# A change to a kernel

A Trainium2 kernel in raw Bass. Each change is traced through the code before it is run; then its result is given, and at the end why.

## The inputs

From the reference program:

~~~python
kernel_name = 'mk_adj_resnorm_d1_adj_512_f7b6cd'
_drawn_inputs = setup_inputs
def setup_inputs(seed: int = 0):
    np.random.seed(seed)
    _w = jnp.asarray
    def _rec_inputs():
        import jax
        import jax.numpy as jnp
        _gk = jax.random.key(seed)
        x = 7.34e-05 + 1 * jax.random.normal(jax.random.fold_in(_gk, 1), (16, 1024, 512), jnp.float32)
        _a = jax.random.bernoulli(jax.random.fold_in(_gk, 2), 0.03125, (1024, 1024))
        _a = jnp.logical_or(_a, jnp.swapaxes(_a, -1, -2))
        _a = jnp.logical_or(_a, jnp.eye(1024, dtype=bool))
        _af = _a.astype(jnp.float32)
        adj = _af
        return x, adj
    x, adj = _rec_inputs()
    def _L0_gnn_setup():
        import jax, jax.numpy as jnp
        import numpy as np
        B, N, D, H = (16, 1025, 512, 8)
        LN_EPS = 1e-05
        def _make_mask(key, n):
            n_proto = n - 1
            adj = jax.random.bernoulli(key, 0.03, (n_proto, n_proto)).astype(jnp.float32)
            adj = jnp.clip(adj + adj.T + jnp.eye(n_proto, dtype=jnp.float32), 0.0, 1.0)
            mask = jnp.zeros((n, n), dtype=jnp.float32)
            mask = mask.at[0, :].set(1.0).at[:, 0].set(1.0)
            mask = mask.at[1:, 1:].set(adj)
            return mask
        key = jax.random.key(seed)
        ks = jax.random.split(key, 7)
        s = 1.0 / np.sqrt(D)
        return {'x': jax.random.normal(ks[0], (B, N, D), dtype=jnp.float32), 'w_qkv': jax.random.uniform(ks[1], (D, 3 * D), dtype=jnp.float32, minval=-s, maxval=s), 'w_proj': jax.random.uniform(ks[2], (D, D), dtype=jnp.float32, minval=-s, maxval=s), 'b_proj': jnp.zeros((D,), dtype=jnp.float32), 'ln_gamma': jnp.ones((D,), dtype=jnp.float32), 'ln_beta': jnp.zeros((D,), dtype=jnp.float32), 'attn_mask': _make_mask(ks[3], N)}
    _L0_gnn_all = _L0_gnn_setup()
    _L0_gnn_in = {k: v for k, v in _L0_gnn_all.items() if k in ('w_qkv', 'w_proj', 'b_proj', 'ln_gamma', 'ln_beta', )}
    del _L0_gnn_all
    return {
        "x": x,
        "adj": adj,
        "L0_gnn_w_qkv": _L0_gnn_in["w_qkv"],
        "L0_gnn_w_proj": _L0_gnn_in["w_proj"],
        "L0_gnn_b_proj": _L0_gnn_in["b_proj"],
        "L0_gnn_ln_gamma": _L0_gnn_in["ln_gamma"],
        "L0_gnn_ln_beta": _L0_gnn_in["ln_beta"],
    }
def setup_inputs(seed=0):
    import zlib
    import numpy as np
    out = dict(_drawn_inputs(seed))
    spreads = {'L0_gnn_b_proj': (0.0, 0.1), 'L0_gnn_ln_gamma': (1.0, 0.2), 'L0_gnn_ln_beta': (0.0, 0.1)}
    factors = {}
    for name, (base, spread) in spreads.items():
        noise = np.random.default_rng([zlib.crc32(name.encode()), seed]).standard_normal(out[name].shape)
        drawn = base * np.exp(spread * noise) if base else spread * noise
        out[name] = jnp.asarray(drawn.astype(out[name].dtype))
    for name, factor in factors.items():
        out[name] = (out[name] * factor).astype(out[name].dtype)
    return out
~~~

## The kernel

This version passes the check below. Parts that the changes do not touch are left out, as marked.

~~~python
from contextlib import ExitStack
import concourse.bass as bass
from concourse import mybir
F32, F16, BF16 = mybir.dt.float32, mybir.dt.float16, mybir.dt.bfloat16
ALU = mybir.AluOpType
ACT = mybir.ActivationFunctionType
P = 128
B, N, D, H = 16, 1024, 512, 8
HD = D // H
T = N // P
KC = D // P
CH = 512
STEPS = 2 * H
SLOTS = T
UNITS = STEPS * SLOTS
LAG = 3
VECTOR_MASKS = (1, 3, 5, 7)
POOL_LOWS = (0, 2, 3, 4, 6, 7)
VECTOR_LOWS = tuple(j for j in range(SLOTS) if j not in POOL_LOWS)
VW = HD + 1 + HD
VP = VW + 1
WSCALE = 256.0
UNSCALE = 1.0 / WSCALE
SCALE = HD ** -0.5
NEG = -1.0e30
EPS = 1e-5
NXT, CUR, PRV = "next", "current", "previous"
TURNS = {
    0: [("QK", 5, CUR), ("QK", 6, CUR), ("OT", 6, PRV), ("OT", 7, PRV)],
    1: [("QK", 7, CUR), ("PJ", 0, PRV)],
    2: [("PJ", 1, PRV), ("QK", 8, CUR)],
    3: [("PJ", 2, PRV), ("QK", 9, CUR)],
    4: [("PJ", 3, PRV), ("QK", 10, CUR)],
    5: [("PJ", 4, PRV), ("QK", 11, CUR)],
    6: [("PJ", 5, PRV), ("QK", 12, CUR)],
    7: [("PJ", 6, PRV), ("QK", 13, CUR)],
    8: [("PJ", 7, PRV), ("QK", 14, CUR), ("OT", 0, CUR), ("OT", 1, CUR)],
    9: [("QK", 15, CUR), ("OT", 2, CUR), ("OT", 3, CUR)],
    10: [("XT", t, NXT) for t in range(T)],
    11: [("QK", 0, NXT), ("QK", 1, NXT)],
    12: [("QK", 2, NXT), ("QK", 3, NXT)],
    13: [("OT", 4, CUR), ("OT", 5, CUR), ("V", 0, NXT), ("V", 1, NXT), ("V", 2, NXT)],
    14: [("V", 3, NXT), ("V", 4, NXT), ("V", 5, NXT)],
    15: [("V", 6, NXT), ("V", 7, NXT), ("QK", 4, NXT)],
}
STACK_AT = {0: [4], 1: [5, 6], 2: [7], 4: [8, 9], 5: [10], 6: [11], 8: [12, 13], 9: [14], 10: [15],
            12: [0, 1], 13: [2, 3]}
MATMULS = {"XT": KC, "OT": T // 2, "QK": 3 * KC, "V": 3 * KC, "PJ": 3 * KC}
def active(b, whose):
    if not isinstance(b, int):
        return True
    return {NXT: b < B - 1, CUR: 0 <= b < B, PRV: b >= 1}[whose]
def turn_numbers(b, vector_only):
    def listed(body):
        return [t for s in range(STEPS) for t in TURNS[s]
                if active(body, t[2]) and not (vector_only and t[0] == "PJ")]
    if isinstance(b, int):
        before = sum(len(listed(x)) for x in range(-1, b))
    else:
        full = len([t for s in range(STEPS) for t in TURNS[s] if not (vector_only and t[0] == "PJ")])
        before = b * full + (len(listed(-1)) + len(listed(0)) - full)
    return {t: (before, i) for i, t in enumerate(listed(b))}
def plus(pair, k):
    return pair[0] + (pair[1] + k)
def parity(b, turn):
    if isinstance(b, int):
        before, i = turn_numbers(b, False)[turn]
        return (before + i) % 2
    before, i = turn_numbers(1, False)[turn]
    return (before + i) % 2
def slot_items(b, s, j):
    items = [(t, i) for t in TURNS[s] for i in range(MATMULS[t[0]])]
    n = len(items)
    return [(t, i) for t, i in items[n * j // SLOTS:n * (j + 1) // SLOTS] if active(b, t[2])]
def turns_ending(b, s, j):
    return [t for t, i in slot_items(b, s, j) if i == MATMULS[t[0]] - 1]
def owner(b, whose):
    return {NXT: b + 1, CUR: b, PRV: b - 1}[whose]
def wait(eng, sem, value):
    if isinstance(value, int) and value <= 0:
        return
    eng.wait_ge(sem, value)
def wait_alone(eng, sem, value):
    wait(eng, sem, value)
    eng.nop(nofuse=True)
def attention_block(nc, x, adj, w_qkv, w_proj, b_proj, gamma, beta, out):
    x_tiles = x.rearrange("b (t p) d -> (b t) p d", p=P)
    out_tiles = out.rearrange("b (t p) d -> (b t) p d", p=P)
    with ExitStack() as ctx:
        def sb(name, shape, dt):
            return ctx.enter_context(nc.sbuf_tensor(name, shape, dt))
        def sem(name):
            return ctx.enter_context(nc.semaphore(name))
        def sems(name, n):
            return [sem(f"{name}{i}") for i in range(n)]
# ... lines 96 to 107 left out
        K_A, K_B, Q_A, Q_B = range(4)
# ... lines 109 to 114 left out
        ot_hi = sb("ot_hi", [P, KC, N], F16)
# ... lines 116 to 120 left out
        x_res = sb("x_res", [P, 2, D], F32)
        y = sb("y", [P, 2, D], F32)
        ln_o = sb("ln_o", [P, D], F32)
        stats = sb("stats", [P, 2, 6], F32)
        mv = sb("mv", [P, 2, 3], F32)
        norm = sb("norm", [P, 2, 2], F32)
        minus_half = sb("minus_half", [P, 1], F32)
        gamma_b = sb("gamma_b", [P, D], F32)
        beta_b = sb("beta_b", [P, D], F32)
        bias_b = sb("bias_b", [P, D], F32)
        ident = sb("ident", [P, P], F32)
        ident_bf = sb("ident_bf", [P, P], BF16)
        ident_h = sb("ident_h", [P, P], F16)
        staging = stack[:, :, :, :, :].rearrange("p a b c n -> p (a b c n)").bitcast(F32)
        w_in = staging[:, 0:KC * 3 * D].rearrange("p (k n) -> p k n", k=KC)
        wp_in = staging[:, 0:KC * D].rearrange("p (k n) -> p k n", k=KC)
        adj_in = staging[:, KC * 3 * D:KC * 3 * D + 2 * N].rearrange("p (a n) -> p a n", a=2)
        def pb(name):
            return ctx.enter_context(nc.psum_tensor(name, [P, CH], F32))
        st_bank = [pb(f"st_bank{i}") for i in range(2)]
        sm_both = ctx.enter_context(nc.psum_tensor("sm_both", [P, 2 * CH], F32))
        pv_bank = [pb(f"pv_bank{i}") for i in range(2)]
        side = [pb(f"side{i}") for i in range(2)]
        w_loaded, wp_loaded, const_loaded = sem("w_loaded"), sem("wp_loaded"), sem("const_loaded")
        adj_loaded = sems("adj_loaded", 2)
        ident_zero, ident_ready, constants_set = sem("ident_zero"), sem("ident_ready"), sem("constants_set")
        half_set = sem("half_set")
        w_hi_ready, w_ready = sem("w_hi_ready"), sem("w_ready")
        mask_q_ready, mask_t_ready, mask_k_ready = sem("mask_q_ready"), sem("mask_t_ready"), sem("mask_k_ready")
        x_loaded = sems("x_loaded", 4)
        k_in = sems("k_in", 2)
        q_in = [sems(f"q_in{i}_", 2) for i in range(2)]
        c_in = sems("c_in", 2)
        v_in = sems("v_in", 2)
        st_ready = sem("st_ready")
        exp16_done = sem("exp16_done")
        masked = sem("masked")
        lo_vector, lo_pool = sem("lo_vector"), sem("lo_pool")
        pv_done = sem("pv_done")
        o_done = sem("o_done")
        recip_done = sem("recip_done")
        sm_ready, max_done = sem("sm_ready"), sem("max_done")
        c_hi_done, c_done, ct_ready, c_row_ready = sem("c_hi_done"), sem("c_done"), sem("ct_ready"), sem("c_row_ready")
        side_ready, side_act, side_dve = sem("side_ready"), sem("side_act"), sem("side_dve")
        xr_loaded, stored = sems("xr_loaded", 2), sems("stored", 2)
        o_biased, xr_biased, sum1_done, ln_scaled, sum2_done = (
            sem("o_biased"), sem("xr_biased"), sem("sum1_done"), sem("ln_scaled"), sem("sum2_done"))
        stat_a, stat_b = sem("stat_a"), sem("stat_b")
        sigma_a, sigma_b = sem("sigma_a"), sem("sigma_b")
        norm_ready = sems("norm_ready", 2)
        ln_ready, out_ready = sem("ln_ready"), sem("out_ready")
        block = ctx.enter_context(nc.Block())
        def bodies(eng, body):
            body(-1)
            body(0)
            with eng.Fori(1, B - 1) as b:
                body(b)
            body(B - 1)
            body(B)
        def fills(batch, pair):
            return batch * 2 + (pair // 2 + 1)
        def max_target(b, s):
            return (b, s + 2) if s + 2 < STEPS else (b + 1, s + 2 - STEPS)
        def row_target(b, s):
            return (b, s + 1) if s + 1 < STEPS else (b + 1, 0)
        def is_batch(b):
            return not isinstance(b, int) or 0 <= b < B
        def unit_before(b, s, j, back):
            k = s * SLOTS + j - back
            return (b, k) if k >= 0 else (b - 1, k + UNITS)
        def pv_unit(b, s, j):
            return unit_before(b, s, j, LAG)
        def count_in(slots, batch, u):
            return (batch * STEPS + u // SLOTS) * len(slots) + sum(j <= u % SLOTS for j in slots)
        def wait_low(eng, batch, u):
            if not is_batch(batch):
                return
            if u % SLOTS in POOL_LOWS:
                eng.wait_ge(lo_pool, count_in(POOL_LOWS, batch, u))
            else:
                eng.wait_ge(lo_vector, count_in(VECTOR_LOWS, batch, u))
        @block.sync
        def _(sp):
            for kc in range(KC):
                sp.dma_start(w_in[:, kc, :], w_qkv[kc * P:(kc + 1) * P, :]).then_inc(w_loaded, 16)
            for t in range(T):
                if t >= 2:
                    sp.wait_ge(mask_q_ready, t - 1)
                sp.dma_start(adj_in[:, t % 2, :], adj[t * P:(t + 1) * P, :]).then_inc(adj_loaded[t % 2], 16)
            for dst, src in ((gamma_b, gamma), (beta_b, beta), (bias_b, b_proj)):
                sp.dma_start(dst[:, :], src.rearrange("(o n) -> o n", o=1).broadcast_to([P, D])).then_inc(const_loaded, 16)
            sp.wait_ge(w_ready, 2 * KC)
            for kc in range(KC):
                sp.dma_start(wp_in[:, kc, :], w_proj[kc * P:(kc + 1) * P, :]).then_inc(wp_loaded, 16)
            def fill_stack(b, s, g):
                whose = NXT if g < 5 and s >= 11 else CUR
                turn = ("QK", g, NXT if g < 5 else CUR)
                made_in = b - 1 if g == 4 else b
                if not active(b, whose):
                    return
                batch = owner(b, whose)
                pair, part = g // 4, g % 4
                sl = pair % 2
                wait_alone(sp, side_dve, plus(turn_numbers(made_in, True)[turn], 1))
                wait(sp, st_ready, batch * UNITS + 32 * (pair - 1))
                for ph in range(2):
                    rows = slice(ph * HD, (ph + 1) * HD)
# ... lines 228 to 235 left out
                    for what, row, src in moves:
                        sp.dma_start(stack[row:row + HD, sl, ph, what, cols], src).then_inc(done, 16)
            def load_x(b, t):
                if active(b, NXT):
                    if t >= 4:
                        wait_alone(sp, side_ready, plus(turn_numbers(b, False)[("XT", t - 4, NXT)], 1))
                    elif is_batch(b):
                        wait_alone(sp, side_ready, plus(turn_numbers(b - 1, False)[("XT", t + 4, NXT)], 1))
                    sp.dma_start(x_nat[:, t % 4, :], x_tiles[(b + 1) * T + t, :, :]).then_inc(x_loaded[t % 4], 16)
            def body(b):
                for s in range(STEPS):
# ... lines 247 to 259 left out
                    for j in range(SLOTS):
# ... lines 261 to 263 left out
                        if j == 4 and is_batch(tb):
                            h, qc = ts // 2, ts % 2
                            wait_alone(sp, c_row_ready, tb * STEPS + (ts + 1))
                            wait(sp, st_ready, tb * UNITS + (ts - 7) * SLOTS)
                            sp.dma_start(stack[HD:HD + 2, (h // 2) % 2, h % 2, Q_B, qc * CH:(qc + 1) * CH],
                                         c_row[:, ts % 2, :]).then_inc(c_in[ts % 2], 16)
                        if active(b, PRV):
                            n0 = b * T - T
                            t = s - 3
                            if j == 6 and 0 <= t < T:
                                wait_alone(sp, out_ready, n0 + (t + 1))
                                sp.dma_start(out_tiles[n0 + t, :, :], x_res[:, t % 2, :]).then_inc(stored[t % 2], 16)
                            t = s - 1
                            if j == 7 and 0 <= t < T:
                                if t >= 2:
                                    wait_alone(sp, stored[t % 2], b * 64 + (t // 2 * 16 - 64))
                                sp.dma_start(x_res[:, t % 2, :], x_tiles[n0 + t, :, :]).then_inc(xr_loaded[t % 2], 16)
            bodies(sp, body)
            for i in range(2):
                sp.wait_ge(stored[i], 16 * B * T // 2)
        @block.tensor
        def _(pe):
            pe.wait_ge(ident_ready, 3)
            for qt in range(T):
                pe.wait_ge(mask_q_ready, qt + 1)
                if qt >= 2:
                    pe.wait_ge(mask_k_ready, qt - 1)
                bank = st_bank[qt % 2][:, :].bitcast(BF16)
                for kt in range(T):
                    last = nc.tensor.transpose(bank[:, kt * P:(kt + 1) * P], mask_q[:, qt, kt * P:(kt + 1) * P],
                                               ident_bf[:, :])
                last.then_inc(mask_t_ready, 1)
            pe.wait_ge(mask_k_ready, T)
            pe.wait_ge(w_ready, 2 * KC + 2 * KC)
            pe.wait_ge(constants_set, 6)
            def side_matmul(b, turn, i):
                kind, idx, whose = turn
                bank = side[parity(b, turn)]
                batch = owner(b, whose)
                if i == 0:
                    number = turn_numbers(b, False)[turn]
                    wait(pe, side_act, plus(number, -1))
                    all_turns = list(turn_numbers(b, False))
                    at = all_turns.index(turn)
                    dve = turn_numbers(b, True)
                    before = len([t for t in all_turns[:at] if t[0] != "PJ"])
                    behind = 0 if at and all_turns[at - 1][0] == "PJ" else 1
                    base = next(iter(dve.values()))[0] if dve else 0
                    wait(pe, side_dve, base + (before - behind))
                k, part = i // 3, i % 3
                if kind == "XT":
                    if i == 0:
                        pe.wait_ge(x_loaded[idx % 4], batch * 32 + (idx // 4 + 1) * 16)
                    mm = nc.tensor.transpose(bank[:, i * P:(i + 1) * P], x_nat[:, idx % 4, i * P:(i + 1) * P], ident[:, :])
                elif kind == "OT":
                    pair, half = idx // 2, idx % 2
                    if i == 0:
                        pe.wait_ge(o_done, batch * STEPS + 4 * (pair + 1))
                    mm = nc.tensor.transpose(bank[:, i * P:(i + 1) * P], o_pair[:, pair % 2, half * 4 + i, :], ident[:, :])
                elif kind == "QK":
                    if i == 0 and idx == 0:
                        pe.wait_ge(side_dve, plus(turn_numbers(b, True)[("XT", T - 1, NXT)], 1))
                    g = idx % 4
                    col = (idx // 4) * P + (D if g < 2 else 0)
                    w = (w_hi, w_hi, w_lo)[part]
                    xt = (xt_hi, xt_lo, xt_hi)[part]
                    mm = nc.tensor.matmul(bank[:, :], w[:, k, col:col + P], xt[:, k, (g % 2) * CH:(g % 2 + 1) * CH],
                                          start=(i == 0), stop=(i == 3 * KC - 1))
                else:
                    if kind == "V":
                        rows, w, cols = (xt_hi, xt_lo, xt_hi)[part], (w_hi, w_hi, w_lo)[part], slice(2 * D, 3 * D)
                    else:
                        rows, w, cols = (ot_hi, ot_lo, ot_hi)[part], (wp_hi, wp_hi, wp_lo)[part], slice(0, D)
                        if i == 0 and idx == 0:
                            pe.wait_ge(side_dve, plus(turn_numbers(b, True)[("OT", 7, PRV)], 1))
                    mm = nc.tensor.matmul(bank[:, :], rows[:, k, idx * P:(idx + 1) * P], w[:, k, cols],
                                          start=(i == 0), stop=(i == 3 * KC - 1))
                if i == MATMULS[kind] - 1:
                    mm.then_inc(side_ready, 1)
            def scores_t(b, s, j):
                h, qc = s // 2, s % 2
                q = slice(qc * CH, (qc + 1) * CH)
                keys = slice(j * P, (j + 1) * P)
                st = stack[:, (h // 2) % 2, h % 2, :, :]
                if j == 0:
                    pe.wait_ge(c_in[s % 2], b * (16 * 8) + (s // 2 + 1) * 16)
                bank = st_bank[j % 2]
                wait(pe, exp16_done, b * UNITS + (s * SLOTS + j - 1))
                nc.tensor.matmul(bank[:, :], st[:, K_A, keys], st[:, Q_A, q], start=True, stop=False)
                mm = nc.tensor.matmul(bank[:, :], st[:, K_B, keys], st[:, Q_B, q], start=False,
                                      stop=j in VECTOR_MASKS)
                if j not in VECTOR_MASKS:
                    mm = nc.tensor.matmul(bank[:, :], ident_bf[:, :], mask_k[:, j, q], start=False, stop=True)
                mm.then_inc(st_ready, 1)
            def times_v(b, s, j):
                ub, u = pv_unit(b, s, j)
# ... lines 360 to 363 left out
                bank = pv_bank[us % 2]
                wait_low(pe, ub, u)
                if kt == 0:
                    wait(pe, o_done, ub * STEPS + (us - 1))
                    pe.wait_ge(c_row_ready, ub * STEPS + (us + 1))
                    if us == 0:
                        pe.wait_ge(side_dve, plus(turn_numbers(b - 1, True)[("V", T - 1, NXT)], 1))
                    if us in (2 * (H - 2), 2 * (H - 1)):
                        pe.wait_ge(v_in[h - (H - 2)], ub * 16 + 16)
# ... lines 373 to 399 left out
            def transpose_c(b, s):
                tb, ts = row_target(b, s)
                if not is_batch(tb):
                    return
                pe.wait_ge(c_done, tb * STEPS + (ts + 1))
                wait(pe, o_done, tb * STEPS + (ts - 1))
                nc.tensor.transpose(pv_bank[ts % 2][:, :].bitcast(F16)[0:8, 0:P], c_neg[:, ts % 2, :], ident_h[:, :]
                                    ).then_inc(ct_ready, 1)
# ... lines 408 to 423 left out
        def _(act):
            act.wait_ge(w_loaded, 16 * KC)
            for kc in range(KC):
                nc.scalar.activation(w_hi[:, kc, :], w_in[:, kc, :], ACT.Copy, scale=WSCALE).then_inc(w_hi_ready, 1)
            for qt in range(T):
                act.wait_ge(mask_t_ready, qt + 1)
                nc.scalar.activation(mask_k[:, :, qt * P:(qt + 1) * P],
                                     st_bank[qt % 2][:, :].bitcast(BF16).rearrange("p (k q) -> p k q", k=T),
                                     ACT.Copy).then_inc(mask_k_ready, 1)
            act.wait_ge(wp_loaded, 16 * KC)
            for kc in range(KC):
                nc.scalar.activation(wp_hi[:, kc, :], wp_in[:, kc, :], ACT.Copy, scale=WSCALE).then_inc(w_hi_ready, 1)
            act.wait_ge(ident_ready, 5)
            def side_out(b, turn):
                kind, idx, whose = turn
                batch = owner(b, whose)
                bank = side[parity(b, turn)]
                act.wait_ge(side_ready, plus(turn_numbers(b, False)[turn], 1))
                if kind == "XT":
                    nc.scalar.activation(xt_hi[:, :, idx * P:(idx + 1) * P], bank[:, :].rearrange("p (k q) -> p k q", k=KC),
                                         ACT.Copy).then_inc(side_act, 1)
                elif kind == "OT":
                    nc.scalar.activation(ot_hi[:, idx // 2, (idx % 2) * CH:(idx % 2 + 1) * CH], bank[:, :],
                                         ACT.Copy).then_inc(side_act, 1)
                elif kind == "QK":
                    pair, part = idx // 4, idx % 4
                    sl = (pair + 1) % 2
                    filled = batch * 2 + (pair - 1) // 2 + 1 if pair else batch * 2
                    if part < 2:
                        wait(act, k_in[sl], filled * 192)
                    else:
                        wait(act, q_in[sl][part % 2], filled * 96)
                    nc.scalar.activation(qk_hi[:, idx % 4, :], bank[:, :], ACT.Copy, scale=UNSCALE).then_inc(side_act, 1)
                elif kind == "V":
                    heads = bank[:, :].rearrange("p (h d) -> p h d", h=H)
                    if idx == 0:
                        wait(act, pv_done, b * UNITS + (H - 2) * 2 * SLOTS)
                        for hh in range(2):
                            wait(act, v_in[hh], batch * 16)
                    nc.scalar.activation(v_live[:, 0:H - 2, idx, 0:HD], heads[:, 0:H - 2, :], ACT.Copy, scale=UNSCALE)
                    nc.scalar.activation(v_next[:, :, idx, 0:HD], heads[:, H - 2:H, :], ACT.Copy, scale=UNSCALE
                                         ).then_inc(side_act, 1)
                else:
                    if idx >= 2:
                        act.wait_ge(sum1_done, batch * T + (idx - 1))
                        act.wait_ge(ln_ready, batch * T + (idx - 1))
                    nc.scalar.activation(y[:, idx % 2, :], bank[:, :], ACT.Copy, scale=UNSCALE).then_inc(side_act, 1)
            def body(b):
                for s in range(STEPS):
                    for j in range(SLOTS):
                        if active(b, CUR):
                            u = s * SLOTS + j
                            if j in VECTOR_MASKS:
                                act.wait_ge(masked, count_in(VECTOR_MASKS, b, u))
                            else:
                                act.wait_ge(st_ready, b * UNITS + (u + 1))
                            wait_low(act, *unit_before(b, s, j, 4))
                            nc.scalar.activation(p32[:, u % 4, :], st_bank[j % 2][:, :], ACT.Exp, scale=SCALE)
                            wait(act, pv_done, b * UNITS + (u - 3))
                            nc.scalar.activation(p_hi[:, u % 4, :], st_bank[j % 2][:, :], ACT.Exp, scale=SCALE
                                                 ).then_inc(exp16_done, 1)
                        for turn in turns_ending(b, s, j):
                            side_out(b, turn)
                        tb, ts = row_target(b, s)
                        if j == 4 and is_batch(tb):
                            act.wait_ge(ct_ready, tb * STEPS + (ts + 1))
                            wait(act, c_in[ts % 2], tb * (16 * 8) + (ts // 2) * 16)
                            nc.scalar.activation(c_row[:, ts % 2, :], pv_bank[ts % 2][:, :].bitcast(F16)[0:8, 0:P],
                                                 ACT.Copy).then_inc(c_row_ready, 1)
                        if active(b, PRV):
                            n0 = b * T - T
                            t = s - 2
                            if j == 7 and 0 <= t < T:
                                act.wait_ge(norm_ready[0], n0 + (t + 1))
                                if t:
                                    act.wait_ge(sum2_done, n0 + t)
                                nc.scalar.activation(ln_o[:, :], y[:, t % 2, :], ACT.Identity, bias=norm[:, 0, 1:2],
                                                     scale=norm[:, 0, 0:1]).then_inc(ln_ready, 1)
                            t = s - 3
                            if j == 5 and 0 <= t < T:
                                act.wait_ge(norm_ready[1], n0 + (t + 1))
                                nc.scalar.activation(x_res[:, t % 2, :], x_res[:, t % 2, :], ACT.Identity,
                                                     bias=norm[:, 1, 1:2], scale=norm[:, 1, 0:1]).then_inc(out_ready, 1)
            bodies(act, body)
        @block.vector
        def _(dve):
            for t in range(T):
                dve.wait_ge(adj_loaded[t % 2], 16 * (t // 2 + 1))
                nc.vector.tensor_scalar(mask_q[:, t, :], adj_in[:, t % 2, :], 0.0, NEG, ALU.is_equal, ALU.mult
                                        ).then_inc(mask_q_ready, 1)
            for kc in range(KC):
                dve.wait_ge(w_hi_ready, kc + 1)
                nc.vector.scalar_tensor_tensor(w_lo[:, kc, :], w_in[:, kc, :], WSCALE, w_hi[:, kc, :],
                                               ALU.mult, ALU.subtract).then_inc(w_ready, 2)
            for kc in range(KC):
                dve.wait_ge(w_hi_ready, KC + kc + 1)
                nc.vector.scalar_tensor_tensor(wp_lo[:, kc, :], wp_in[:, kc, :], WSCALE, wp_hi[:, kc, :],
                                               ALU.mult, ALU.subtract).then_inc(w_ready, 2)
            dve.wait_ge(w_ready, 4 * KC)
            dve.wait_ge(mask_q_ready, T)
            for sl in range(2):
                nc.vector.memset(stack[HD:P, sl, :, K_B:K_B + 1, :], 0.0).then_inc(constants_set, 1)
                nc.vector.memset(stack[HD:P, sl, :, Q_B:Q_B + 1, :], 0.0).then_inc(constants_set, 1)
            dve.wait_ge(constants_set, 4)
            for sl in range(2):
                nc.vector.memset(stack[HD:HD + 2, sl, :, K_B:K_B + 1, :], 1.0).then_inc(constants_set, 1)
            def side_out(b, turn):
                kind, idx, whose = turn
                if kind == "PJ":
                    return
                bank = side[parity(b, turn)]
                dve.wait_ge(side_act, plus(turn_numbers(b, False)[turn], 1))
                if kind == "XT":
                    at = slice(idx * P, (idx + 1) * P)
                    nc.vector.tensor_tensor(xt_lo[:, :, at], bank[:, :].rearrange("p (k q) -> p k q", k=KC),
                                            xt_hi[:, :, at], ALU.subtract).then_inc(side_dve, 1)
                elif kind == "OT":
                    at = slice((idx % 2) * CH, (idx % 2 + 1) * CH)
                    nc.vector.tensor_tensor(ot_lo[:, idx // 2, at], bank[:, :], ot_hi[:, idx // 2, at],
                                            ALU.subtract).then_inc(side_dve, 1)
                elif kind == "QK":
                    nc.vector.scalar_tensor_tensor(qk_lo[:, idx % 4, :], bank[:, :], UNSCALE, qk_hi[:, idx % 4, :],
                                                   ALU.mult, ALU.subtract).then_inc(side_dve, 1)
                else:
                    heads = bank[:, :].rearrange("p (h d) -> p h d", h=H)
                    nc.vector.scalar_tensor_tensor(v_live[:, 0:H - 2, idx, HD + 1:VW], heads[:, 0:H - 2, :], UNSCALE,
                                                   v_live[:, 0:H - 2, idx, 0:HD], ALU.mult, ALU.subtract)
                    nc.vector.scalar_tensor_tensor(v_next[:, :, idx, HD + 1:VW], heads[:, H - 2:H, :], UNSCALE,
                                                   v_next[:, :, idx, 0:HD], ALU.mult, ALU.subtract
                                                   ).then_inc(side_dve, 1)
            def negate_c(b, s):
                tb, ts = row_target(b, s)
                if not is_batch(tb):
                    return
                m = ts % 2
                dve.wait_ge(max_done, tb * (STEPS * 4) + (ts + 1) * 4)
                wait(dve, c_row_ready, tb * STEPS + (ts - 1))
                nc.vector.tensor_scalar(c_neg[:, m, 0:4], c_max[:, m, :], -1.0, None, ALU.mult).then_inc(c_hi_done, 1)
                dve.wait_ge(c_hi_done, tb * STEPS + (ts + 1))
                nc.vector.scalar_tensor_tensor(c_neg[:, m, 4:8], c_max[:, m, :], -1.0, c_neg[:, m, 0:4],
                                               ALU.mult, ALU.subtract).then_inc(c_done, 1)
            def take_max(b, s, j):
                tb, ts = max_target(b, s)
                if not is_batch(tb):
                    return
                tile = j // 2
                qt = (ts % 2) * 4 + tile
                if tile == 0:
                    wait(dve, c_done, tb * STEPS + (ts - 1))
                wait_alone(dve, sm_ready, tb * (STEPS * 4) + (ts * 4 + tile + 1))
                nc.vector.tensor_tensor_reduce(out=sm_both[:, :], in0=sm_both[:, :], in1=mask_q[:, qt, :], scale=1.0,
                                               scalar=-3.0e38, op0=ALU.add, op1=ALU.max,
                                               accum_out=c_max[:, ts % 2, tile:tile + 1]).then_inc(max_done, 1)
# ... lines 577 to 598 left out
            def norm_stats(which, src, done, scaled, n, part):
                if part == 0:
                    nc.vector.bn_stats(stats[:, which, :], src).then_inc(done, 1)
                elif part == 1:
                    wait_alone(dve, done, n * 3 + 1)
                    nc.vector.bn_aggr(mv[:, which, 0:2], stats[:, which, :]).then_inc(done, 1)
                elif part == 2:
                    dve.wait_ge(done, n * 3 + 2)
                    nc.vector.tensor_scalar(mv[:, which, 2:3], mv[:, which, 1:2], EPS, None, ALU.add).then_inc(done, 1)
                elif part == 4:
                    dve.wait_ge(scaled, n + 1)
                    nc.vector.tensor_scalar(norm[:, which, 1:2], mv[:, which, 0:1], norm[:, which, 0:1], -1.0,
                                            ALU.mult, ALU.mult).then_inc(norm_ready[which], 1)
            def body(b):
                for s in range(STEPS):
                    for j in range(SLOTS):
                        if active(b, CUR):
                            u = s * SLOTS + j
                            if j in VECTOR_MASKS:
                                q = slice((s % 2) * CH, (s % 2 + 1) * CH)
                                dve.wait_ge(st_ready, b * UNITS + (u + 1))
                                nc.vector.tensor_tensor(st_bank[j % 2][:, :], st_bank[j % 2][:, :], mask_k[:, j, q],
                                                        ALU.add).then_inc(masked, 1)
                        if j % 2:
                            take_max(b, s, j)
                        if active(b, CUR) and j - 1 in VECTOR_LOWS:
                            u = s * SLOTS + j - 1
                            dve.wait_ge(exp16_done, b * UNITS + (u + 1))
                            nc.vector.tensor_tensor(p_lo[:, u % 4, :], p32[:, u % 4, :], p_hi[:, u % 4, :],
                                                    ALU.subtract).then_inc(lo_vector, 1)
                        if j == LAG - 1:
                            normalise(b, s)
                        for turn in turns_ending(b, s, j):
                            side_out(b, turn)
                        if j == 0:
                            negate_c(b, s)
                        if active(b, PRV):
                            t = s - 2
                            n = b * T + (t - T)
                            if 0 <= t < T and 2 <= j < 7:
                                if j == 2:
                                    dve.wait_ge(o_biased, n + 1)
                                    if t:
                                        dve.wait_ge(ln_ready, n)
                                norm_stats(0, y[:, t % 2, :], stat_a, sigma_a, n, j - 2)
                            t = s - 3
                            n = b * T + (t - T)
                            if 0 <= t < T and j < 5:
                                if j == 0:
                                    dve.wait_ge(sum2_done, n + 1)
                                    if t:
                                        dve.wait_ge(out_ready, n)
                                norm_stats(1, x_res[:, t % 2, :], stat_b, sigma_b, n, j)
            bodies(dve, body)
        @block.gpsimd
        def _(pool):
            for m in (ident, ident_bf, ident_h):
                nc.gpsimd.memset(m[:, :], 0.0).then_inc(ident_zero, 1)
            pool.wait_ge(ident_zero, 3)
            for m in (ident, ident_bf, ident_h):
                nc.gpsimd.affine_select(out=m[:, :], in_=m[:, :], compare_op=ALU.not_equal, fill=1.0, base=0,
                                        pattern=[[-1, P]], channel_multiplier=1).then_inc(ident_ready, 1)
            for v in (v_live, v_next):
                nc.gpsimd.memset(v[:, :, :, :], 1.0).then_inc(ident_ready, 1)
            nc.gpsimd.memset(minus_half[:, :], -0.5).then_inc(half_set, 1)
            pool.wait_ge(half_set, 1)
            pool.wait_ge(const_loaded, 48)
            def one_over_sigma(b, which, stat, scaled, t):
                n = b * T + (t - T)
                pool.wait_ge(stat, n * 3 + 3)
                nc.gpsimd.tensor_tensor(norm[:, which, 0:1], mv[:, which, 2:3], minus_half[:, :], ALU.pow
                                        ).then_inc(scaled, 1)
            def layer_norm_parts(b, s, j):
                t = s - 2
                n = b * T + (t - T)
                yt, xt = y[:, t % 2, :], x_res[:, t % 2, :]
                if 0 <= t < T and j == 0:
                    pool.wait_ge(side_act, plus(turn_numbers(b, False)[("PJ", t, PRV)], 1))
                    nc.gpsimd.tensor_tensor(yt, yt, bias_b[:, :], ALU.add).then_inc(o_biased, 1)
                if 0 <= t < T and j == 1:
                    pool.wait_ge(xr_loaded[t % 2], b * 64 + (t // 2 * 16 - 64 + 16))
                    nc.gpsimd.tensor_tensor(xt, xt, beta_b[:, :], ALU.add).then_inc(xr_biased, 1)
                if 1 <= t <= T and j == 3:
                    one_over_sigma(b, 1, stat_b, sigma_b, t - 1)
                if 0 <= t < T and j == 2:
                    pool.wait_ge(o_biased, n + 1)
                    pool.wait_ge(xr_biased, n + 1)
                    nc.gpsimd.tensor_tensor(xt, xt, yt, ALU.add).then_inc(sum1_done, 1)
                if 0 <= t < T and j == 5:
                    one_over_sigma(b, 0, stat_a, sigma_a, t)
                if 0 <= t < T and j == 7:
                    pool.wait_ge(ln_ready, n + 1)
                    nc.gpsimd.tensor_tensor(ln_o[:, :], ln_o[:, :], gamma_b[:, :], ALU.mult).then_inc(ln_scaled, 1)
                    pool.wait_ge(ln_scaled, n + 1)
                    pool.wait_ge(sum1_done, n + 1)
                    nc.gpsimd.tensor_tensor(xt, xt, ln_o[:, :], ALU.add).then_inc(sum2_done, 1)
            def body(b):
                for s in range(STEPS):
                    for j in range(SLOTS):
                        if active(b, PRV):
                            layer_norm_parts(b, s, j)
                        if active(b, CUR) and j in POOL_LOWS:
                            u = s * SLOTS + j
                            pool.wait_ge(exp16_done, b * UNITS + (u + 1))
                            nc.gpsimd.tensor_tensor(p_lo[:, u % 4, :], p32[:, u % 4, :], p_hi[:, u % 4, :],
                                                    ALU.subtract).then_inc(lo_pool, 1)
            bodies(pool, body)
_INS = ["x", "adj", "L0_gnn_w_qkv", "L0_gnn_w_proj", "L0_gnn_b_proj", "L0_gnn_ln_gamma", "L0_gnn_ln_beta"]
def kernel(**inputs):
# ... lines 708 to 712 left out
    for name in _INS:
        a = np.ascontiguousarray(inputs[name])
        arrays[f"in_{name}"] = a
        args.append(nc.dram_tensor(f"in_{name}", a.shape, mybir.dt.from_np(a.dtype), kind="ExternalInput").ap())
    out = nc.dram_tensor("out_0", (B, N, D), F32, kind="ExternalOutput").ap()
# ... lines 718 to 721 left out
~~~

## The check

Each version is built for the chip and then run in the instruction-level simulator with its race detector on. The run must end, and the outputs must be finite and agree with the reference within bounds. A version can fail by a data race, a semaphore race, a deadlock, NaN or inf, wrong values, a read of memory that it has not written, or a refusal by the build. The simulator fills memory that was never written with NaN and refuses most reads of bytes that still belong to an earlier tile.

## Change 1, to the kernel above

~~~diff
--- before.py
+++ after.py
@@ -24,6 +24,7 @@
 SCALE = HD ** -0.5
 NEG = -1.0e30
 EPS = 1e-5
+BIAS_LO = 32
 NXT, CUR, PRV = "next", "current", "previous"
 TURNS = {
     0: [("QK", 5, CUR), ("QK", 6, CUR), ("OT", 6, PRV), ("OT", 7, PRV)],
@@ -45,7 +46,7 @@
 }
 STACK_AT = {0: [4], 1: [5, 6], 2: [7], 4: [8, 9], 5: [10], 6: [11], 8: [12, 13], 9: [14], 10: [15],
             12: [0, 1], 13: [2, 3]}
-MATMULS = {"XT": KC, "OT": T // 2, "QK": 3 * KC, "V": 3 * KC, "PJ": 3 * KC}
+MATMULS = {"XT": KC, "OT": T // 2, "QK": 3 * KC, "V": 3 * KC, "PJ": 3 * KC + 1}
 def active(b, whose):
     if not isinstance(b, int):
         return True
@@ -127,7 +128,8 @@
         minus_half = sb("minus_half", [P, 1], F32)
         gamma_b = sb("gamma_b", [P, D], F32)
         beta_b = sb("beta_b", [P, D], F32)
-        bias_b = sb("bias_b", [P, D], F32)
+        ones = sb("ones", [P, P], F16)
+        bias_rows = sb("bias_rows", [P, D], F16)
         ident = sb("ident", [P, P], F32)
         ident_bf = sb("ident_bf", [P, P], BF16)
         ident_h = sb("ident_h", [P, P], F16)
@@ -144,7 +146,7 @@
         w_loaded, wp_loaded, const_loaded = sem("w_loaded"), sem("wp_loaded"), sem("const_loaded")
         adj_loaded = sems("adj_loaded", 2)
         ident_zero, ident_ready, constants_set = sem("ident_zero"), sem("ident_ready"), sem("constants_set")
-        half_set = sem("half_set")
+        half_set, bias_ready, bias_zero = sem("half_set"), sem("bias_ready"), sem("bias_zero")
         w_hi_ready, w_ready = sem("w_hi_ready"), sem("w_ready")
         mask_q_ready, mask_t_ready, mask_k_ready = sem("mask_q_ready"), sem("mask_t_ready"), sem("mask_k_ready")
         x_loaded = sems("x_loaded", 4)
@@ -163,8 +165,8 @@
         c_hi_done, c_done, ct_ready, c_row_ready = sem("c_hi_done"), sem("c_done"), sem("ct_ready"), sem("c_row_ready")
         side_ready, side_act, side_dve = sem("side_ready"), sem("side_act"), sem("side_dve")
         xr_loaded, stored = sems("xr_loaded", 2), sems("stored", 2)
-        o_biased, xr_biased, sum1_done, ln_scaled, sum2_done = (
-            sem("o_biased"), sem("xr_biased"), sem("sum1_done"), sem("ln_scaled"), sem("sum2_done"))
+        xr_biased, sum1_done, ln_scaled, sum2_done = (
+            sem("xr_biased"), sem("sum1_done"), sem("ln_scaled"), sem("sum2_done"))
         stat_a, stat_b = sem("stat_a"), sem("stat_b")
         sigma_a, sigma_b = sem("sigma_a"), sem("sigma_b")
         norm_ready = sems("norm_ready", 2)
@@ -207,8 +209,10 @@
                 if t >= 2:
                     sp.wait_ge(mask_q_ready, t - 1)
                 sp.dma_start(adj_in[:, t % 2, :], adj[t * P:(t + 1) * P, :]).then_inc(adj_loaded[t % 2], 16)
-            for dst, src in ((gamma_b, gamma), (beta_b, beta), (bias_b, b_proj)):
+            for dst, src in ((gamma_b, gamma), (beta_b, beta)):
                 sp.dma_start(dst[:, :], src.rearrange("(o n) -> o n", o=1).broadcast_to([P, D])).then_inc(const_loaded, 16)
+            for row in (0, BIAS_LO):
+                sp.dma_start(ln_o[row:row + 1, :], b_proj.rearrange("(o n) -> o n", o=1)).then_inc(const_loaded, 16)
             sp.wait_ge(w_ready, 2 * KC)
             for kc in range(KC):
                 sp.dma_start(wp_in[:, kc, :], w_proj[kc * P:(kc + 1) * P, :]).then_inc(wp_loaded, 16)
@@ -296,6 +300,7 @@
             pe.wait_ge(mask_k_ready, T)
             pe.wait_ge(w_ready, 2 * KC + 2 * KC)
             pe.wait_ge(constants_set, 6)
+            pe.wait_ge(bias_ready, 3)
             def side_matmul(b, turn, i):
                 kind, idx, whose = turn
                 bank = side[parity(b, turn)]
@@ -310,7 +315,7 @@
                     behind = 0 if at and all_turns[at - 1][0] == "PJ" else 1
                     base = next(iter(dve.values()))[0] if dve else 0
                     wait(pe, side_dve, base + (before - behind))
-                k, part = i // 3, i % 3
+                k, part = min(i // 3, KC - 1), i % 3
                 if kind == "XT":
                     if i == 0:
                         pe.wait_ge(x_loaded[idx % 4], batch * 32 + (idx // 4 + 1) * 16)
@@ -336,8 +341,11 @@
                         rows, w, cols = (ot_hi, ot_lo, ot_hi)[part], (wp_hi, wp_hi, wp_lo)[part], slice(0, D)
                         if i == 0 and idx == 0:
                             pe.wait_ge(side_dve, plus(turn_numbers(b, True)[("OT", 7, PRV)], 1))
-                    mm = nc.tensor.matmul(bank[:, :], rows[:, k, idx * P:(idx + 1) * P], w[:, k, cols],
-                                          start=(i == 0), stop=(i == 3 * KC - 1))
+                    if i < 3 * KC:
+                        mm = nc.tensor.matmul(bank[:, :], rows[:, k, idx * P:(idx + 1) * P], w[:, k, cols],
+                                              start=(i == 0), stop=(i == MATMULS[kind] - 1))
+                    else:
+                        mm = nc.tensor.matmul(bank[:, :], ones[:, :], bias_rows[:, :], start=False, stop=True)
                 if i == MATMULS[kind] - 1:
                     mm.then_inc(side_ready, 1)
             def scores_t(b, s, j):
@@ -433,6 +441,11 @@
             act.wait_ge(wp_loaded, 16 * KC)
             for kc in range(KC):
                 nc.scalar.activation(wp_hi[:, kc, :], wp_in[:, kc, :], ACT.Copy, scale=WSCALE).then_inc(w_hi_ready, 1)
+            act.wait_ge(const_loaded, 64)
+            act.wait_ge(bias_zero, 1)
+            nc.scalar.activation(bias_rows[0:1, :], ln_o[0:1, :], ACT.Copy, scale=WSCALE).then_inc(bias_ready, 1)
+            nc.scalar.activation(ot_hi[BIAS_LO:BIAS_LO + 1, 0, 0:D], ln_o[BIAS_LO:BIAS_LO + 1, :], ACT.Copy,
+                                 scale=WSCALE).then_inc(bias_ready, 1)
             act.wait_ge(ident_ready, 5)
             def side_out(b, turn):
                 kind, idx, whose = turn
@@ -493,7 +506,7 @@
                         if active(b, PRV):
                             n0 = b * T - T
                             t = s - 2
-                            if j == 7 and 0 <= t < T:
+                            if j == 5 and 0 <= t < T:
                                 act.wait_ge(norm_ready[0], n0 + (t + 1))
                                 if t:
                                     act.wait_ge(sum2_done, n0 + t)
@@ -519,6 +532,11 @@
                 dve.wait_ge(w_hi_ready, KC + kc + 1)
                 nc.vector.scalar_tensor_tensor(wp_lo[:, kc, :], wp_in[:, kc, :], WSCALE, wp_hi[:, kc, :],
                                                ALU.mult, ALU.subtract).then_inc(w_ready, 2)
+            nc.vector.memset(bias_rows[:, :], 0.0).then_inc(bias_zero, 1)
+            dve.wait_ge(bias_ready, 2)
+            nc.vector.scalar_tensor_tensor(bias_rows[BIAS_LO:BIAS_LO + 1, :], ln_o[BIAS_LO:BIAS_LO + 1, :], WSCALE,
+                                           ot_hi[BIAS_LO:BIAS_LO + 1, 0, 0:D], ALU.mult, ALU.subtract
+                                           ).then_inc(bias_ready, 1)
             dve.wait_ge(w_ready, 4 * KC)
             dve.wait_ge(mask_q_ready, T)
             for sl in range(2):
@@ -635,12 +653,12 @@
                         if active(b, PRV):
                             t = s - 2
                             n = b * T + (t - T)
-                            if 0 <= t < T and 2 <= j < 7:
-                                if j == 2:
-                                    dve.wait_ge(o_biased, n + 1)
+                            if 0 <= t < T and j < 5:
+                                if j == 0:
+                                    dve.wait_ge(side_act, plus(turn_numbers(b, False)[("PJ", t, PRV)], 1))
                                     if t:
                                         dve.wait_ge(ln_ready, n)
-                                norm_stats(0, y[:, t % 2, :], stat_a, sigma_a, n, j - 2)
+                                norm_stats(0, y[:, t % 2, :], stat_a, sigma_a, n, j)
                             t = s - 3
                             n = b * T + (t - T)
                             if 0 <= t < T and j < 5:
@@ -662,7 +680,7 @@
                 nc.gpsimd.memset(v[:, :, :, :], 1.0).then_inc(ident_ready, 1)
             nc.gpsimd.memset(minus_half[:, :], -0.5).then_inc(half_set, 1)
             pool.wait_ge(half_set, 1)
-            pool.wait_ge(const_loaded, 48)
+            pool.wait_ge(const_loaded, 64)
             def one_over_sigma(b, which, stat, scaled, t):
                 n = b * T + (t - T)
                 pool.wait_ge(stat, n * 3 + 3)
@@ -673,22 +691,20 @@
                 n = b * T + (t - T)
                 yt, xt = y[:, t % 2, :], x_res[:, t % 2, :]
                 if 0 <= t < T and j == 0:
-                    pool.wait_ge(side_act, plus(turn_numbers(b, False)[("PJ", t, PRV)], 1))
-                    nc.gpsimd.tensor_tensor(yt, yt, bias_b[:, :], ALU.add).then_inc(o_biased, 1)
-                if 0 <= t < T and j == 1:
                     pool.wait_ge(xr_loaded[t % 2], b * 64 + (t // 2 * 16 - 64 + 16))
                     nc.gpsimd.tensor_tensor(xt, xt, beta_b[:, :], ALU.add).then_inc(xr_biased, 1)
+                if 0 <= t < T and j == 1:
+                    pool.wait_ge(side_act, plus(turn_numbers(b, False)[("PJ", t, PRV)], 1))
+                    pool.wait_ge(xr_biased, n + 1)
+                    nc.gpsimd.tensor_tensor(xt, xt, yt, ALU.add).then_inc(sum1_done, 1)
+                if 0 <= t < T and j == 3:
+                    one_over_sigma(b, 0, stat_a, sigma_a, t)
                 if 1 <= t <= T and j == 3:
                     one_over_sigma(b, 1, stat_b, sigma_b, t - 1)
-                if 0 <= t < T and j == 2:
-                    pool.wait_ge(o_biased, n + 1)
-                    pool.wait_ge(xr_biased, n + 1)
-                    nc.gpsimd.tensor_tensor(xt, xt, yt, ALU.add).then_inc(sum1_done, 1)
-                if 0 <= t < T and j == 5:
-                    one_over_sigma(b, 0, stat_a, sigma_a, t)
-                if 0 <= t < T and j == 7:
+                if 0 <= t < T and j == 6:
                     pool.wait_ge(ln_ready, n + 1)
                     nc.gpsimd.tensor_tensor(ln_o[:, :], ln_o[:, :], gamma_b[:, :], ALU.mult).then_inc(ln_scaled, 1)
+                if 0 <= t < T and j == 7:
                     pool.wait_ge(ln_scaled, n + 1)
                     pool.wait_ge(sum1_done, n + 1)
                     nc.gpsimd.tensor_tensor(xt, xt, ln_o[:, :], ALU.add).then_inc(sum2_done, 1)
~~~

### Trace

1. Hunks in order, what each touches.
 - `BIAS_LO = 32`; `MATMULS["PJ"]` goes from 12 to 13.
 - `bias_b` is removed; `ones` [P, P] F16 and `bias_rows` [P, D] F16 are new in SBUF.
 - Semaphores `bias_ready` and `bias_zero` are added and `o_biased` is dropped.
 - SP: one broadcast becomes two one-row loads of `b_proj` into `ln_o` rows 0 and 32.
 - PE: waits `bias_ready` 3; `k` is clamped; the thirteenth PJ matmul uses `ones` and `bias_rows`.
 - ACT: two scaled copies in the preamble; the layer-norm scale moves from slot 7 to slot 5.
 - DVE: a memset, a subtraction into row 32, and the first statistics move from slots 2-6 to 0-4.
 - Pool: `const_loaded` 64; the layer-norm parts are shuffled and the bias add is gone.

2. Constant loads. `const_loaded` now gets gamma, beta, row 0 and row 32, so 4 × 16 = 64. ACT and Pool both wait for 64, the total of all the increments, so no partial set of DMAs can satisfy either wait. The Trainium skill says only the full 16 of each DMA means that its data has landed; waiting for the whole total meets that.

3. Bias split ordering. DVE runs `memset(bias_rows[:, :], 0.0).then_inc(bias_zero, 1)`, ACT waits `bias_zero` 1 and writes row 0, then row 32 of `ot_hi`, giving `bias_ready` 1 and 2. DVE waits 2 and writes row 32 of `bias_rows`, giving 3. Can another increment meet the wait for 2? Only ACT's two come before DVE's own, which is behind that wait. Row 32 operands all start at partition 32, one quadrant, so the two SBUF inputs are not in different quadrants. DVE's second write of row 32 after its own memset is ordered through `bias_zero` and ACT's increments.

4. Does the preamble stall? DVE reaches the memset after `w_hi_ready` 8, which ACT gives before its `const_loaded` wait. SP issues the four constant loads before `sp.wait_ge(w_ready, 2 * KC)`, and that value comes from DVE's `w_lo` loop. Nothing cycles.

5. Scratch reuse. `ot_hi` row 32 and `ln_o` are written again in the bodies. The first OT write on ACT needs `side_ready`, raised by PE after `pe.wait_ge(bias_ready, 3)`, which follows DVE's last read. `ln_o` in the layer norm comes later still. Ordered.

6. The thirteenth matmul: `nc.tensor.matmul(bank[:, :], ones[:, :], bias_rows[:, :], start=False, stop=True)`. Shapes: [128, 128] stationary, [128, 512] moving, F16 both, output one 2 KiB bank. Rows 0 and 32 of `bias_rows` hold 256·b split into high and low; the others are 0. With a stationary of 1.0 everywhere the sum is 256·b, and `scale=UNSCALE` gives b. The indices: for i = 12, `k = min(4, 3) = 3`, part 0, so `rows` and `w` are named but unused. For i = 11 of PJ, `stop` is false; for V, `MATMULS[kind] - 1` is 11 as before. Increment rides on i = 12. The arithmetic is right provided `ones` holds 1.0.

7. Who writes `ones`? Every line of the diff that names it: the declaration `ones = sb("ones", [P, P], F16)` and the matmul operand. The Pool preamble memsets `ident`, `ident_bf`, `ident_h`, then `for v in (v_live, v_next)`, then `minus_half`. DVE memsets `stack` slices and `bias_rows`. ACT writes `bias_rows` and `ot_hi`. None writes `ones`. Could a left-out line? The name is born in this diff, and left-out lines are those that the change does not touch, so a write there would have had no `ones` to name before. `constants_set` 6 counts only the stack memsets and `bias_ready` 3 only the bias rows, so no wait stands for such a fill either.

8. When is it read? PJ belongs to PRV, `active` only for b ≥ 1. Bodies -1 and 0 skip PJ; the first is PJ 0 in step 1 of the body for b = 1. There `ones` is still as allocated, so the stationary load takes 128 × 128 halves that were never written, filled with NaN by the simulator. NaN times 0 is NaN, so all of `bank` would be spoiled, and with it `y`, `stats` and the output. The read happens on every schedule.

9. Remaining: the layer-norm moves. Tile t, step s = t + 2. PJ t ends in step t + 1, so DVE's `side_act` wait at j = 0 is behind a completed turn in program order. DVE parts 0, 1, 2 run at slots 0, 1, 2; Pool slot 3 waits `stat_a` n·3+3; DVE part 4 at slot 4 waits `sigma_a`; ACT slot 5 waits `norm_ready[0]`; Pool slot 6 scales `ln_o`, slot 7 adds. The chain advances in slots without a cycle. At t = 0 the `ln_ready` wait is skipped, at t = 7 the step is 9, inside 16.

10. Dropped `o_biased` waits. Pool's add reads `y` after `side_act`, which ACT raises on writing it; DVE reads the same unmodified `y`. ACT overwrites `y[idx % 2]` only after `sum1_done` and `ln_ready`, and `ln_ready` follows `norm_ready[0]`, which follows `bn_stats`. In-place `xt` adds: `xr_biased` n+1 stands before the second, `sum1_done` n+1 before the third. `x_res` is loaded at step t + 1 slot 7, and Pool waits `xr_loaded` at the next slot 0; only time is lost. `norm[:, 0, 0:1]` is rewritten by Pool after `stat_a`, behind DVE's `ln_ready` n wait.

11. Left-out parts (`normalise`, `times_v`, `scores_for_max`, `fill_stack`) are not judged; none can supply `ones`.

12. Weighing. Synchronisation and arithmetic hold as far as printed; the one certain fault is the operand `ones` with no writer, met in the first PJ turn. The read of unwritten SBUF comes first, and the NaN in the sums is its consequence. The forecast is a failure as a read of never-written memory, with NaN the next likeliest label.

Verdict before the run: it reads memory that it has not written, or goes out of bounds (chance of passing: 3 in 100).

### Result

The version read memory that it had not written, or went out of bounds.

~~~text
RuntimeError: Attempt to read data for sbuf tensor ones (id: 39) accessed memory that's uninitialized
~~~

## Trying a fix

Step 7 found this fault: the message names `ones`, which the change declares and the thirteenth PJ matmul reads, while no line writes it. A repair needs a fill with 1.0 ordered before PE; the DVE preamble suits, because `bias_zero` already leads through ACT and `bias_ready` to PE.

~~~diff
--- before.py
+++ after.py
@@ -443,5 +443,5 @@
                 nc.scalar.activation(wp_hi[:, kc, :], wp_in[:, kc, :], ACT.Copy, scale=WSCALE).then_inc(w_hi_ready, 1)
             act.wait_ge(const_loaded, 64)
-            act.wait_ge(bias_zero, 1)
+            act.wait_ge(bias_zero, 2)
             nc.scalar.activation(bias_rows[0:1, :], ln_o[0:1, :], ACT.Copy, scale=WSCALE).then_inc(bias_ready, 1)
             nc.scalar.activation(ot_hi[BIAS_LO:BIAS_LO + 1, 0, 0:D], ln_o[BIAS_LO:BIAS_LO + 1, :], ACT.Copy,
@@ -533,4 +533,5 @@
                 nc.vector.scalar_tensor_tensor(wp_lo[:, kc, :], wp_in[:, kc, :], WSCALE, wp_hi[:, kc, :],
                                                ALU.mult, ALU.subtract).then_inc(w_ready, 2)
+            nc.vector.memset(ones[:, :], 1.0).then_inc(bias_zero, 1)
             nc.vector.memset(bias_rows[:, :], 0.0).then_inc(bias_zero, 1)
             dve.wait_ge(bias_ready, 2)
~~~

Both memsets must finish before ACT passes 2, and ACT's increments lead to `bias_ready` 3, for which PE waits; so `ones` holds 1.0 before PJ. The count is exact: `bias_zero` has two increments and one waiter, with no cycle. The remaining risk is a second fault that the early stop hid, most likely in the moved layer-norm slots, whose traced waits appear ordered. A pass is likely. Chance of passing: 88 in 100.

The patched version passed the check.

The pass confirms that the filled operand removes the fault and that no second one was hidden behind it; the patched version was not run on a chip. The patch cures: 1.0 is written, and ACT's wait for 2, the total on `bias_zero`, carries that order to PE. The fill could also count on `constants_set`, with PE waiting for 7, if it stood after `dve.wait_ge(constants_set, 4)`; placed before it, its increment could stand in for one of the four memsets that this wait counts. The slot moves were not tested alone.

## Why change 1 failed

The rule is the checker's: what a plain matmul takes as an operand, `ones` here, must be written before it is read. A wait orders only writes that some increment stands for. Before the change these lines were protected because a PJ turn read only filled operands, and the bias came from `bias_b`, which a DMA loaded and `const_loaded` counted.

A chip would be harmed too (not run): by the code the bias enters as `ones` times the two non-zero rows, 0 and 32, of `bias_rows`, so whatever SBUF held there would scale the projection bias.

The trace in hindsight. The forecast was right, and by the real cause. Step 7 decided it by listing every line that names the operand; step 8 dated the first read.

Steps 7 and 8 hold, and so do the recounts: 4 × 16 = 64 on `const_loaded`, six stack memsets on `constants_set`, three increments on `bias_ready`.

Step 7 excluded the left-out lines by argument, since the name is new in the diff; the message bears that out. The pass of the patched version agrees, for the simulator, with steps 9 and 10 on the slot moves and the dropped `o_biased` waits, though no run tested them alone. The NaN spread in step 8 was not run, because the checker stopped at the read.

To carry over. When a change adds a tile that an instruction reads, find the line that writes it, under its own name or through a view of it, and check that the reader's waits, directly or through another engine, include that write.
